# A change to a kernel

A Trainium2 kernel in Tile for eight cores. Each change is traced through the code before it is run; then its result is given, and at the end why.

## The inputs

From the reference program:

~~~python
kernel_name = 'mk_vit_tower_cls_d1_tok_img768_r4_731d1c'
~~~

The reference program's inputs, by name, type and shape, before any split over the cores:

~~~text
x: bfloat16 [32, 64, 64, 3]
cls_tok: bfloat16 [1, 1, 192]
L0_tok_W0: bfloat16 [192, 192]
L0_tok_b0: bfloat16 [192]
L0_tok_W1: bfloat16 [768, 192]
L0_tok_b1: bfloat16 [192]
L0_tok_W2: bfloat16 [3072, 192]
L0_tok_b2: bfloat16 [192]
L0_attn_Wq: bfloat16 [192, 512]
L0_attn_Wk: bfloat16 [192, 512]
L0_attn_Wv: bfloat16 [192, 768]
L0_attn_Wrk: bfloat16 [32, 512]
L0_attn_r_w_bias: bfloat16 [8, 64]
L0_attn_r_r_bias: bfloat16 [8, 64]
L0_attn_Wo: bfloat16 [768, 192]
L0_attn_bo: bfloat16 [192]
L0_ffn_in_weight: bfloat16 [768, 192]
L0_ffn_in_bias: bfloat16 [768]
L0_ffn_out_weight: bfloat16 [768, 192]
~~~

## The kernel

This version passes the check below.

~~~python
import numpy as np
import ml_dtypes
from concourse import mybir
AF = mybir.ActivationFunctionType
ALU = mybir.AluOpType
AX = mybir.AxisListType
BF = mybir.dt.bfloat16
F32 = mybir.dt.float32
T = 85
NTOK = 340
HT = 170
EPS = 1e-5
def input_shard_spec():
    return {"x": (("core_a", "core_b", "hbm"), None, None, None)}
def _positional(pos):
    nb = 16
    pow_rate = np.exp(np.log(T + 1) / nb).astype(np.float32)
    widths = pow_rate ** np.arange(1, nb + 1, dtype=np.float32) - np.float32(1.0)
    emb = (widths[None, :] > np.abs(pos)[:, None]).astype(np.float32)
    return np.concatenate([emb, np.sign(pos)[:, None] * emb], axis=-1)
NBIG = 176
C_ID, C_BIG, C_MASK = 0, 128, 128 + NBIG
NCONST = 128 + NBIG + 88
def _consts():
    c = np.zeros((128, NCONST), np.float32)
    c[:, C_ID:C_ID + 128] = np.eye(128)
    for j in range(4):
        u = np.arange(NBIG, dtype=np.float32) - 84 - j
        c[j * 32:(j + 1) * 32, C_BIG:C_BIG + NBIG] = _positional(u).T
        c[j * 32:(j + 1) * 32, C_MASK:C_MASK + 88] = (np.arange(88) % 4 == j)[None, :]
    ind = np.zeros((4, 4, T), np.float32)
    ind[0, :, 1:65] = 1
    ind[1, :, 65:81] = 1
    ind[2, :, 81:85] = 1
    ind[3, :, 0] = 1
    return c.astype(ml_dtypes.bfloat16), ind.reshape(4, NTOK).astype(ml_dtypes.bfloat16)
def kernel(tc, ins, outs):
    nc = tc.nc
    A = {k: v[:] for k, v in ins.items()}
    out = outs[0][:]
    cn, ind_np = _consts()
    cdram = nc.inline_tensor(cn, name="consts")
    idram = nc.inline_tensor(ind_np, name="indic")
    mm, tr = nc.tensor.matmul, nc.tensor.transpose
    act, dve, pool = nc.scalar, nc.vector, nc.gpsimd
    with tc.sbuf_pool(name="w", bufs=1) as wp, tc.psum_pool(name="ps", bufs=4) as pp:
        cur = [0]
        def ps(dt=F32):
            return pp.tile([128, 512 if dt == F32 else 1024], dt, name=f"ps{cur[0]}", tag=f"ps{cur[0]}")
        def sb(shape, name, dt=BF):
            return wp.tile(shape, dt, name=name)
        x_sb = sb([32, 1536], "x_sb")
        nc.sync.dma_start(out=x_sb[:], in_=A["x"].flatten().rearrange("(p f) -> p f", p=32))
        cst = sb([128, NCONST], "cst")
        nc.scalar.dma_start(out=cst[:], in_=cdram[:])
        w0 = sb([96, 2, 192], "w0")
        nc.sync.dma_start(out=w0[:], in_=A["L0_tok_W0"].rearrange("(p e) d -> p e d", e=2))
        w1 = sb([96, 2, 4, 192], "w1")
        nc.sync.dma_start(out=w1[:], in_=A["L0_tok_W1"].rearrange("(r p e) d -> p r e d", r=2, e=4))
        rows = sb([4, 192], "rows")
        for i, nm in enumerate(("L0_tok_b0", "L0_tok_b1", "L0_tok_b2")):
            nc.gpsimd.dma_start(out=rows[i:i + 1, :], in_=A[nm].unsqueeze(0))
        nc.gpsimd.dma_start(out=rows[3:4, :], in_=A["cls_tok"][0])
        indc = sb([4, NTOK], "indc")
        nc.scalar.dma_start(out=indc[:], in_=idram[:])
        wq_raw = sb([96, 2, 512], "wq_raw")
        nc.sync.dma_start(out=wq_raw[:], in_=A["L0_attn_Wq"].rearrange("(e p) d -> p e d", e=2))
        wrk = sb([32, 512], "wrk")
        nc.sync.dma_start(out=wrk[:], in_=A["L0_attn_Wrk"])
        w2 = []
        for q in range(4):
            t = sb([96, 8, 192], f"w2_{q}")
            nc.sync.dma_start(out=t[:], in_=A["L0_tok_W2"][q * 768:(q + 1) * 768, :].rearrange("(p e) d -> p e d", e=8))
            w2.append(t)
        wqs = sb([97, 2, 512], "wqs")
        nc.gpsimd.dma_start(out=wqs[96:97, 1, :], in_=A["L0_attn_r_w_bias"].flatten().unsqueeze(0))
        rrb = sb([4, 128], "rrb")
        nc.gpsimd.dma_start(out=rrb[:], in_=A["L0_attn_r_r_bias"].rearrange("(c h) k -> c (h k)", c=4))
        wk = sb([96, 2, 512], "wk")
        nc.sync.dma_start(out=wk[:], in_=A["L0_attn_Wk"].rearrange("(e p) d -> p e d", e=2))
        wv = sb([96, 2, 768], "wv")
        nc.sync.dma_start(out=wv[:], in_=A["L0_attn_Wv"].rearrange("(e p) d -> p e d", e=2))
        win = sb([128, 6, 192], "win")
        nc.sync.dma_start(out=win[:], in_=A["L0_ffn_in_weight"].rearrange("(p j) d -> p j d", j=6))
        wo = sb([128, 6, 192], "wo")
        nc.sync.dma_start(out=wo[:], in_=A["L0_attn_Wo"].rearrange("(p j) d -> p j d", j=6))
        wout = sb([128, 6, 192], "wout")
        nc.sync.dma_start(out=wout[:], in_=A["L0_ffn_out_weight"].rearrange("(p j) d -> p j d", j=6))
        bo = sb([1, 192], "bo")
        nc.gpsimd.dma_start(out=bo[:], in_=A["L0_attn_bo"].unsqueeze(0))
        inb = sb([97, 768], "inb")
        nc.gpsimd.dma_start(out=inb[96:97, :], in_=A["L0_ffn_in_bias"].unsqueeze(0))
        ident = cst[:, C_ID:C_ID + 128]
        mask = cst[:, C_MASK:C_MASK + T]
        ones = sb([128, HT], "ones")
        dve.memset(ones[:], 1.0)
        cm = sb([96, 2, 96], "cm")
        dve.memset(cm[:, 1, :], -1.0)
        dve.tensor_scalar(cm[:, 0, :], cst[0:96, 0:96], 192.0, -1.0, ALU.mult, ALU.add)
        epsb = sb([128, 2], "epsb", F32)
        dve.memset(epsb[:, 0:1], EPS)
        dve.memset(epsb[:, 1:2], -float(np.log(192.0)))
        act.preload_act_table_set("natural_log_exp_and_others")
        gblk, xn, xn2, v = [], [], [], []
        for h in range(2):
            g = sb([128, 22, 4, 16], f"gblk{h}")
            pool.memset(g[:, 21], 0.0)
            gblk.append(g)
            a = sb([97, 2, HT], f"xn{h}")
            pool.memset(a[96:97, 1, :], 1.0)
            xn.append(a)
            a = sb([97, 2, HT], f"xn2{h}")
            pool.memset(a[96:97, 1, :], 1.0)
            xn2.append(a)
            vv = []
            for b in range(2):
                a = sb([T, 8, 97], f"v{h}{b}")
                pool.memset(a[:, :, 96:97], 1.0)
                vv.append(a)
            v.append(vv)
        warm = sb([128, 512], "warm")
        dve.memset(warm[:], 0.0)
        wps = ps()
        for i in range(9):
            mm(wps[:], warm[:, 0:128], warm[:], start=True, stop=True)
        xts = []
        for (E, NW) in ((2, 8), (4, 4), (8, 2)):
            xs = sb([32, NW, 8, 192 // NW], f"xs{E}")
            dve.tensor_copy(xs[:], x_sb[:].rearrange("q (ph nw c) -> q nw ph c", ph=8, nw=NW))
            xv = xs[:].rearrange("q nw ph c -> q nw (ph c)").rearrange("q nw (i e) -> q nw i e", e=E)
            p = ps(BF)
            for e in range(E):
                for nw in range(NW):
                    o = (e * NW + nw) * 32
                    tr(p[0:96, o:o + 32], xv[:, nw, :, e], ident[0:32, 0:32])
            t = sb([96, E, NW, 4, 8], f"xt{E}")
            dve.tensor_copy(t[:].rearrange("p e w b n -> p (e w b n)"), p[0:96, 0:512])
            xts.append(t)
        x8t, x16t, x32t = xts
        h1 = sb([96, 2, NTOK], "h1")
        pe_ = []
        for e in range(2):
            p = ps()
            d = slice(e * 96, (e + 1) * 96)
            tk = p[0:96, 0:NTOK].rearrange("p (b t) -> p b t", b=4)
            mm(p[0:96, 0:NTOK], rows[:, d], indc[:], start=True, stop=False, skip_group_check=True)
            o8 = tk[:, :, 1:65].rearrange("p b (n w) -> p b n w", n=8)
            for k in range(2):
                mm(o8, w0[:, k, d], x8t[:, k].rearrange("p w b n -> p b n w"), start=False, stop=False, skip_group_check=True)
            pe_.append((p, tk, d))
        for e in range(2):
            p, tk, d = pe_[e]
            o16 = tk[:, :, 65:81].rearrange("p b (n w) -> p b n w", n=4)
            for r in range(2):
                for k in range(4):
                    rhs = x16t[:, k].rearrange("p w b (n r) -> p r b n w", r=2)[:, r]
                    mm(o16, w1[:, r, k, d], rhs, start=False, stop=False, skip_group_check=True)
        cur[0] = 1
        dve.tensor_scalar_mul(wqs[0:96], wq_raw[:], 0.125)
        wqt = sb([128, 4, 193], "wqt")
        wrkt = sb([128, 4, 32], "wrkt")
        p = ps(BF)
        for c in range(4):
            for e in range(2):
                tr(p[:, c * 192 + e * 96:c * 192 + (e + 1) * 96], wqs[0:96, e, c * 128:(c + 1) * 128], ident[0:96, 0:96])
        tr(p[:, 768:772], rrb[:], ident[0:4, 0:4])
        for c in range(4):
            tr(p[:, 800 + c * 32:832 + c * 32], wrk[:, c * 128:(c + 1) * 128], ident[0:32, 0:32])
        dve.tensor_copy(wqt[:, :, 0:192], p[:, 0:768].rearrange("p (c d) -> p c d", c=4))
        dve.tensor_copy(wqt[:, :, 192], p[:, 768:772])
        dve.tensor_copy(wrkt[:].rearrange("p c f -> p (c f)"), p[:, 800:928])
        cw = sb([97, 2, 2, 4, 128], "cw")
        for par in range(2):
            rs = slice(par * 64, par * 64 + 64)
            for e in range(2):
                p = ps()
                M = 96 + e
                for hh in range(4):
                    mm(p[0:M, hh * 128:(hh + 1) * 128], wqt[rs, hh, e * 96:e * 96 + M],
                       wrkt[rs, hh, :].unsqueeze(1).to_broadcast([64, 4, 32]),
                       start=(hh == 0), stop=(hh == 3), skip_group_check=True)
                act.activation(cw[0:M, e, par].rearrange("p h f -> p (h f)"), p[0:M, 0:512], AF.Copy)
        for q in range(4):
            for e in range(2):
                p, tk, d = pe_[e]
                o32 = tk[:, :, 81:85].rearrange("p b (n w) -> p b n w", n=2)
                for k in range(8):
                    rhs = x32t[:, k].rearrange("p w b (n q) -> p q b n w", q=4)[:, q]
                    mm(o32, w2[q][:, k, d], rhs, start=False, stop=(q == 3 and k == 7), skip_group_check=True)
        for e in range(2):
            dve.tensor_copy(h1[:, e, :], pe_[e][0][0:96, 0:NTOK])
        wint = sb([97, 2, 6, 128], "wint")
        pool.tensor_copy(wint[96:97, 1].rearrange("o j p -> o p j"), inb[96:97, :].rearrange("o (p j) -> o p j", j=6))
        for e in range(2):
            p = ps(BF)
            for j in range(6):
                tr(p[0:96, j * 128:(j + 1) * 128], win[:, j, e * 96:(e + 1) * 96], ident)
            dve.tensor_copy(wint[0:96, e].rearrange("p j q -> p (j q)"), p[0:96, 0:768])
        def layernorm(src, dst, h):
            p = ps()
            for eo in range(2):
                for ei in range(2):
                    mm(p[0:96, eo * HT:(eo + 1) * HT], cm[:, 0 if ei == eo else 1, :], src[ei],
                       start=(eo == 0 and ei == 0), stop=(ei == 1), skip_group_check=True)
            sq = sb([96, 2 * HT], f"sq{h}_{dst.name}")
            act.activation(sq[:], p[0:96, 0:2 * HT], AF.Square)
            vp = ps()
            for e in range(2):
                mm(vp[0:96, 0:HT], ones[0:96, 0:96], sq[:, e * HT:(e + 1) * HT], start=(e == 0), stop=(e == 1))
            lnv = sb([96, HT], f"ln{h}_{dst.name}", F32)
            act.activation(lnv[:], vp[0:96, 0:HT], AF.Ln, bias=epsb[0:96, 0:1], scale=1.0 / 192.0 ** 3)
            rstd = sb([96, HT], f"rs{h}_{dst.name}", F32)
            act.activation(rstd[:], lnv[:], AF.Exp, bias=epsb[0:96, 1:2], scale=-0.5)
            dve.tensor_tensor(dst[0:96], p[0:96, 0:2 * HT].rearrange("p (e t) -> p e t", e=2),
                              rstd[:].unsqueeze(1).to_broadcast([96, 2, HT]), op=ALU.mult)
        fin = [sb([T, 2, 192], f"fin{h}") for h in range(2)]
        every = [sb([T, 8, 384], f"every{h}") for h in range(2)]
        h2s, ots = [], []
        def attention(h):
            cur[0] = h
            ts = slice(h * HT, (h + 1) * HT)
            xh = xn[h]
            layernorm([h1[:, 0, ts], h1[:, 1, ts]], xh, h)
            K = (96, 97)
            gb = gblk[h]
            for hh in range(4):
                p = ps()
                for par in range(2):
                    for e in range(2):
                        mm(p[:, par * HT:(par + 1) * HT],
                           cw[0:K[e], e, par, hh, :],
                           xh[0:K[e], e, :], start=(par == 0 and e == 0), stop=(e == 1), skip_group_check=True)
                o = gb[:].rearrange("p a j (b r c) -> p (a j) b r c", b=2, r=2)[:, 0:T, :, :, hh].rearrange("p t b r -> p r b t")
                dve.tensor_tensor(o, p[:, 0:2 * HT].rearrange("p (r b t) -> p r b t", r=2, b=2),
                                  mask.unsqueeze(1).unsqueeze(1).to_broadcast([128, 2, 2, T]), op=ALU.mult)
            qt = sb([128, 4, HT], f"qt{h}")
            kt = sb([128, 4, HT], f"kt{h}")
            for (w, dst, isq) in ((wqs, qt, True), (wk, kt, False)):
                for cp in range(2):
                    p = ps()
                    for c2 in range(2):
                        c = cp * 2 + c2
                        for e in range(2):
                            kk = K[e] if isq else 96
                            mm(p[:, c2 * HT:(c2 + 1) * HT], w[0:kk, e, c * 128:(c + 1) * 128], xh[0:kk, e, :],
                               start=(c2 == 0 and e == 0), stop=(e == 1), skip_group_check=True)
                    act.activation(dst[:, cp * 2:cp * 2 + 2, :].rearrange("p c t -> p (c t)"), p[:, 0:2 * HT], AF.Copy)
            relt = sb([T, 16, T], f"relt{h}")
            for g0 in range(0, 22, 8):
                g1 = min(22, g0 + 8)
                p = ps()
                for a in range(g0, g1):
                    mm(p[0:T, (a - g0) * 64:(a - g0 + 1) * 64], cst[:, C_BIG + 84 - 4 * a:C_BIG + 84 - 4 * a + T],
                       gb[:, a].rearrange("p j n -> p (j n)"), start=(a == g0), stop=(a == g1 - 1), skip_group_check=True)
                t0, t1 = 4 * g0, min(T, 4 * g1)
                dve.tensor_copy(relt[:, :, t0:t1], p[0:T, 0:(t1 - t0) * 16].rearrange("s (t n) -> s n t", n=16))
            for b in range(2):
                for g in range(2):
                    p = ps()
                    for e in range(2):
                        mm(p[0:T, 0:384], xh[0:96, e, b * T:(b + 1) * T], wv[:, e, g * 384:(g + 1) * 384], start=(e == 0), stop=(e == 1))
                    act.activation(v[h][b][:, g * 4:(g + 1) * 4, 0:96], p[0:T, 0:384].rearrange("p (n v) -> p n v", n=4), AF.Copy)
            negm = sb([T, 16], f"negm{h}")
            pt = sb([T, 16, T], f"pt{h}")
            o_sb = sb([T, 2, 8, 96], f"o{h}")
            ot = sb([128, 6, HT], f"ot{h}")
            ots.append(ot)
            rec = sb([T, 16], f"rec{h}", F32)
            for b in range(2):
                bt = slice(b * T, (b + 1) * T)
                lp = [ps(), ps()]
                for par in range(2):
                    rs = slice(par * 64, par * 64 + 64)
                    for hh in range(4):
                        mm(lp[par][0:T, hh * T:(hh + 1) * T], qt[rs, hh, bt], kt[rs, hh, bt], start=(hh == 0), stop=False, skip_group_check=True)
                for par in range(2):
                    for hh in range(4):
                        i = b * 8 + par * 4 + hh
                        mm(lp[par][0:T, hh * T:(hh + 1) * T], relt[:, i, :], ident[0:T, 0:T], start=False, stop=(hh == 3), skip_group_check=True)
                    i = b * 8 + par * 4
                    dve.tensor_reduce(negm[:, i:i + 4], lp[par][0:T, 0:4 * T].rearrange("p (n s) -> p n s", n=4), axis=AX.X, op=ALU.max, negate=True)
                lt = [ps(), ps()]
                for par in range(2):
                    i = b * 8 + par * 4
                    mm(lt[par][0:T, 0:4 * T], ident[0:T, 0:T], relt[:, i:i + 4, :].rearrange("p n t -> p (n t)"), start=True, stop=False, skip_group_check=True)
                for par in range(2):
                    rs = slice(par * 64, par * 64 + 64)
                    for hh in range(4):
                        mm(lt[par][0:T, hh * T:(hh + 1) * T], kt[rs, hh, bt], qt[rs, hh, bt], start=False, stop=False, skip_group_check=True)
                for par in range(2):
                    for hh in range(4):
                        i = b * 8 + par * 4 + hh
                        mm(lt[par][0:T, hh * T:(hh + 1) * T], negm[:, i:i + 1].to_broadcast([T, T]), ident[0:T, 0:T], start=False, stop=(hh == 3), skip_group_check=True)
                    i = b * 8 + par * 4
                    act.activation(pt[:, i:i + 4, :].rearrange("p n t -> p (n t)"), lt[par][0:T, 0:4 * T], AF.Exp)
                for par in range(2):
                    p = ps()
                    for hh in range(4):
                        i = b * 8 + par * 4 + hh
                        mm(p[0:T, hh * 97:(hh + 1) * 97], pt[:, i, :], v[h][b][:, 2 * hh + par, :], start=(hh == 0), stop=(hh == 3), skip_group_check=True)
                    i = b * 8 + par * 4
                    pv = p[0:T, 0:388].rearrange("p (n v) -> p n v", n=4)
                    dve.reciprocal(rec[:, i:i + 4], pv[:, :, 96])
                    dve.tensor_tensor(o_sb[:, b].rearrange("p (n r) v -> p n r v", r=2)[:, :, par, :], pv[:, :, 0:96],
                                      rec[:, i:i + 4].unsqueeze(2).to_broadcast([T, 4, 96]), op=ALU.mult)
                p = ps(BF)
                ov = o_sb[:, b].rearrange("p n v -> p (n v)").rearrange("p (q c) -> p q c", c=6)
                for c in range(6):
                    tr(p[:, c * 86:c * 86 + T], ov[:, :, c], ident[0:T, 0:T])
                dve.tensor_copy(ot[:, :, bt], p[:, 0:516].rearrange("p (c t) -> p c t", c=6)[:, :, 0:T])
            p = ps()
            for e in range(2):
                d = slice(e * 96, (e + 1) * 96)
                po = p[0:96, e * HT:(e + 1) * HT]
                mm(po, bo[:, d], ones[0:1, 0:HT], start=(e == 0), stop=False, skip_group_check=True)
                for c in range(6):
                    mm(po, wo[:, c, d], ot[:, c, :], start=False, stop=(c == 5), skip_group_check=True)
            h2 = sb([96, 2, HT], f"h2{h}")
            dve.tensor_tensor(h2[:], p[0:96, 0:2 * HT].rearrange("p (e t) -> p e t", e=2), h1[:, :, ts], op=ALU.add)
            h2s.append(h2)
            layernorm([h2[:, 0, :], h2[:, 1, :]], xn2[h], h)
        def ffn(h):
            cur[0] = h
            K = (96, 97)
            gl = sb([128, 6, HT], f"gl{h}")
            for g in range(2):
                p = ps()
                for j3 in range(3):
                    j = g * 3 + j3
                    for e in range(2):
                        mm(p[:, j3 * HT:(j3 + 1) * HT], wint[0:K[e], e, j, :], xn2[h][0:K[e], e, :], start=(j3 == 0 and e == 0), stop=(e == 1), skip_group_check=True)
                act.activation(gl[:, g * 3:g * 3 + 3, :].rearrange("p j t -> p (j t)"), p[:, 0:3 * HT], AF.Gelu)
            p = ps()
            for r in range(2):
                for e in range(2):
                    mm(p[0:T, r * 192 + e * 96:r * 192 + (e + 1) * 96], h2s[h][:, e, :].rearrange("p (t r) -> p r t", r=2)[:, r, :], ident[0:96, 0:96],
                       start=(r == 0 and e == 0), stop=False, skip_group_check=True)
                for j in range(6):
                    mm(p[0:T, r * 192:(r + 1) * 192], gl[:, j, :].rearrange("p (t r) -> p r t", r=2)[:, r, :], wout[:, j, :],
                       start=False, stop=(j == 5), skip_group_check=True)
            dve.tensor_copy(fin[h][:].rearrange("p r d -> p (r d)"), p[0:T, 0:384])
        attention(0)
        attention(1)
        ffn(0)
        ffn(1)
        with tc.collective(replica_groups=[list(range(8))], shared_outs=[every[0][:], every[1][:]], sems=2) as cc:
            for h in range(2):
                inc = cc.remote_dma_broadcast_einops(every[h][:], fin[h][:].rearrange("p r d -> p (r d)"), remote_sem=cc.sems[h], repeat="R p f -> S p R f")
            for h in range(2):
                cc.wait_inc(cc.sems[h], inc, acquire=[every[h][:]])
        for h in range(2):
            dst = out.rearrange("b t d -> (b t) d").rearrange("(q h p r) d -> h p q (r d)", q=8, h=2, r=2)[h]
            nc.sync.dma_start(out=dst, in_=every[h][:])
~~~

## The check

Each version is built for the chip and then run in the instruction-level simulator with its race detector on. The run must end, and the outputs must be finite and agree with the reference within bounds. A version can fail by a data race, a semaphore race, a deadlock, NaN or inf, wrong values, a read of memory that it has not written, or a refusal by the build. The simulator fills memory that was never written with NaN and refuses most reads of bytes that still belong to an earlier tile. Tile gives a tile its slot at its first write; tiles of one tag take their slots in the order in which the code first writes them, while other ready work may be reordered; a deadlock over slots is found when the kernel is built.

## Change 1, to the kernel above

~~~diff
--- before.py
+++ after.py
@@ -49,33 +49,33 @@
             return pp.tile([128, 512 if dt == F32 else 1024], dt, name=f"ps{cur[0]}", tag=f"ps{cur[0]}")
         def sb(shape, name, dt=BF):
             return wp.tile(shape, dt, name=name)
-        x_sb = sb([32, 1536], "x_sb")
-        nc.sync.dma_start(out=x_sb[:], in_=A["x"].flatten().rearrange("(p f) -> p f", p=32))
+        x_sb = sb([64, 768], "x_sb")
+        nc.sync.dma_start(out=x_sb[:], in_=A["x"].flatten().rearrange("(p f) -> p f", p=64))
         cst = sb([128, NCONST], "cst")
         nc.scalar.dma_start(out=cst[:], in_=cdram[:])
         w0 = sb([96, 2, 192], "w0")
-        nc.sync.dma_start(out=w0[:], in_=A["L0_tok_W0"].rearrange("(p e) d -> p e d", e=2))
-        w1 = sb([96, 2, 4, 192], "w1")
-        nc.sync.dma_start(out=w1[:], in_=A["L0_tok_W1"].rearrange("(r p e) d -> p r e d", r=2, e=4))
+        nc.sync.dma_start(out=w0[:], in_=A["L0_tok_W0"].rearrange("(k p) d -> p k d", k=2))
+        w1 = sb([96, 8 * 192 + 32], "w1")
+        nc.scalar.dma_start(out=w1[:, 0:1536].rearrange("p (g f) -> p g f", g=4),
+                            in_=A["L0_tok_W1"].rearrange("(g p e) d -> p g (e d)", g=4, e=2))
+        wq = sb([97, 2, 512], "wq")
+        nc.sync.dma_start(out=wq[0:96], in_=A["L0_attn_Wq"].rearrange("(e p) d -> p e d", e=2))
         rows = sb([4, 192], "rows")
         for i, nm in enumerate(("L0_tok_b0", "L0_tok_b1", "L0_tok_b2")):
             nc.gpsimd.dma_start(out=rows[i:i + 1, :], in_=A[nm].unsqueeze(0))
         nc.gpsimd.dma_start(out=rows[3:4, :], in_=A["cls_tok"][0])
+        wrk = sb([32, 512], "wrk")
+        nc.scalar.dma_start(out=wrk[:], in_=A["L0_attn_Wrk"])
         indc = sb([4, NTOK], "indc")
         nc.scalar.dma_start(out=indc[:], in_=idram[:])
-        wq_raw = sb([96, 2, 512], "wq_raw")
-        nc.sync.dma_start(out=wq_raw[:], in_=A["L0_attn_Wq"].rearrange("(e p) d -> p e d", e=2))
-        wrk = sb([32, 512], "wrk")
-        nc.sync.dma_start(out=wrk[:], in_=A["L0_attn_Wrk"])
-        w2 = []
+        nc.gpsimd.dma_start(out=wq[96:97, 1, :], in_=A["L0_attn_r_w_bias"].flatten().unsqueeze(0))
+        rb = sb([8, 128], "rb")
+        nc.gpsimd.dma_start(out=rb[0:4], in_=A["L0_attn_r_r_bias"].rearrange("(c h) k -> c (h k)", c=4))
+        nc.gpsimd.dma_start(out=rb[4:8], in_=A["L0_attn_r_w_bias"].rearrange("(c h) k -> c (h k)", c=4))
+        w2 = sb([128, 24 * 192 + 32], "w2")
         for q in range(4):
-            t = sb([96, 8, 192], f"w2_{q}")
-            nc.sync.dma_start(out=t[:], in_=A["L0_tok_W2"][q * 768:(q + 1) * 768, :].rearrange("(p e) d -> p e d", e=8))
-            w2.append(t)
-        wqs = sb([97, 2, 512], "wqs")
-        nc.gpsimd.dma_start(out=wqs[96:97, 1, :], in_=A["L0_attn_r_w_bias"].flatten().unsqueeze(0))
-        rrb = sb([4, 128], "rrb")
-        nc.gpsimd.dma_start(out=rrb[:], in_=A["L0_attn_r_r_bias"].rearrange("(c h) k -> c (h k)", c=4))
+            nc.sync.dma_start(out=w2[:, q * 1152:(q + 1) * 1152].rearrange("p (g f) -> p g f", g=2),
+                              in_=A["L0_tok_W2"][q * 768:(q + 1) * 768, :].rearrange("(g p e) d -> p g (e d)", g=2, e=3))
         wk = sb([96, 2, 512], "wk")
         nc.sync.dma_start(out=wk[:], in_=A["L0_attn_Wk"].rearrange("(e p) d -> p e d", e=2))
         wv = sb([96, 2, 768], "wv")
@@ -92,16 +92,23 @@
         nc.gpsimd.dma_start(out=inb[96:97, :], in_=A["L0_ffn_in_bias"].unsqueeze(0))
         ident = cst[:, C_ID:C_ID + 128]
         mask = cst[:, C_MASK:C_MASK + T]
-        ones = sb([128, HT], "ones")
+        warm = sb([128, 512], "warm")
+        dve.memset(warm[:], 0.0)
+        ones = sb([128, 128], "ones")
         dve.memset(ones[:], 1.0)
-        cm = sb([96, 2, 96], "cm")
-        dve.memset(cm[:, 1, :], -1.0)
-        dve.tensor_scalar(cm[:, 0, :], cst[0:96, 0:96], 192.0, -1.0, ALU.mult, ALU.add)
-        epsb = sb([128, 2], "epsb", F32)
-        dve.memset(epsb[:, 0:1], EPS)
-        dve.memset(epsb[:, 1:2], -float(np.log(192.0)))
+        epsb = sb([128, 1], "epsb", F32)
+        dve.memset(epsb[:], EPS * 192.0 * 192.0)
         act.preload_act_table_set("natural_log_exp_and_others")
-        gblk, xn, xn2, v = [], [], [], []
+        xs8 = sb([64, 768 + 32], "xs8")
+        xs16 = sb([64, 768 + 64], "xs16")
+        xs32 = sb([64, 768], "xs32")
+        dve.memset(xs8[:, 768:], 0.0)
+        dve.memset(xs16[:, 768:], 0.0)
+        dve.memset(w1[:, 1536:], 0.0)
+        dve.memset(w2[:, 24 * 192:], 0.0)
+        wz = sb([128, 4, 2, 128], "wz")
+        pool.memset(wz[:], 0.0)
+        gblk, xn, xn2, v, kzs = [], [], [], [], []
         for h in range(2):
             g = sb([128, 22, 4, 16], f"gblk{h}")
             pool.memset(g[:, 21], 0.0)
@@ -112,90 +119,114 @@
             a = sb([97, 2, HT], f"xn2{h}")
             pool.memset(a[96:97, 1, :], 1.0)
             xn2.append(a)
+            kz = sb([128, 4, 2, HT], f"kz{h}")
+            pool.memset(kz[0:64, :, 1], 0.0)
+            pool.memset(kz[64:128, :, 0], 0.0)
+            kzs.append(kz)
             vv = []
             for b in range(2):
                 a = sb([T, 8, 97], f"v{h}{b}")
                 pool.memset(a[:, :, 96:97], 1.0)
                 vv.append(a)
             v.append(vv)
-        warm = sb([128, 512], "warm")
-        dve.memset(warm[:], 0.0)
+        cur[0] = 1
         wps = ps()
-        for i in range(9):
-            mm(wps[:], warm[:, 0:128], warm[:], start=True, stop=True)
-        xts = []
-        for (E, NW) in ((2, 8), (4, 4), (8, 2)):
-            xs = sb([32, NW, 8, 192 // NW], f"xs{E}")
-            dve.tensor_copy(xs[:], x_sb[:].rearrange("q (ph nw c) -> q nw ph c", ph=8, nw=NW))
-            xv = xs[:].rearrange("q nw ph c -> q nw (ph c)").rearrange("q nw (i e) -> q nw i e", e=E)
-            p = ps(BF)
-            for e in range(E):
-                for nw in range(NW):
-                    o = (e * NW + nw) * 32
-                    tr(p[0:96, o:o + 32], xv[:, nw, :, e], ident[0:32, 0:32])
-            t = sb([96, E, NW, 4, 8], f"xt{E}")
-            dve.tensor_copy(t[:].rearrange("p e w b n -> p (e w b n)"), p[0:96, 0:512])
-            xts.append(t)
-        x8t, x16t, x32t = xts
+        def warmup(n, N=512):
+            for _ in range(n):
+                mm(wps[:, 0:N], warm[:, 0:128], warm[:, 0:N], start=True, stop=True)
+        warmup(6)
+        xv = x_sb[:].rearrange("q (ph f) -> q ph f", ph=4)
+        dve.tensor_copy(xs8[:, 0:768].rearrange("q (w ph c) -> q w ph c", w=8, ph=4), xv.rearrange("q ph (w c) -> q w ph c", w=8))
+        dve.tensor_copy(xs16[:, 0:768].rearrange("q (w ph c) -> q w ph c", w=4, ph=4), xv.rearrange("q ph (w c) -> q w ph c", w=4))
+        dve.tensor_copy(xs32[:].rearrange("q (w ph c) -> q w ph c", w=2, ph=4), xv.rearrange("q ph (w c) -> q w ph c", w=2))
+        x8t = sb([96, 8, 64], "x8t")
+        x16t = sb([96, 2, 4, 4, 4, 2, 2], "x16t")
+        x32t = sb([128, 3, 2, 4, 2, 4, 2], "x32t")
+        i64 = ident[0:64, 0:64]
+        p = ps(BF)
+        for w in range(8):
+            tr(p[:, w * 64:(w + 1) * 64], xs8[:, w * 96:w * 96 + 128], i64)
+        dve.tensor_copy(x8t[:].rearrange("p w f -> p (w f)"), p[0:96, 0:512])
+        p = ps(BF)
+        for e in range(2):
+            for w in range(4):
+                o = (e * 4 + w) * 64
+                tr(p[:, o:o + 64], xs16[:, w * 192 + e:w * 192 + e + 255:2], i64)
+        dve.tensor_copy(x16t[:].rearrange("p e w b n r k -> p (e w b n r k)"), p[0:96, 0:512])
+        p = ps(BF)
+        for e in range(3):
+            for w in range(2):
+                o = (e * 2 + w) * 64
+                tr(p[:, o:o + 64], xs32[:, w * 384 + e:w * 384 + e + 382:3], i64)
+        act.activation(x32t[:].rearrange("p e w b n q k -> p (e w b n q k)"), p[:, 0:384], AF.Copy)
+        cur[0] = 0
         h1 = sb([96, 2, NTOK], "h1")
         pe_ = []
         for e in range(2):
             p = ps()
             d = slice(e * 96, (e + 1) * 96)
-            tk = p[0:96, 0:NTOK].rearrange("p (b t) -> p b t", b=4)
-            mm(p[0:96, 0:NTOK], rows[:, d], indc[:], start=True, stop=False, skip_group_check=True)
-            o8 = tk[:, :, 1:65].rearrange("p b (n w) -> p b n w", n=8)
-            for k in range(2):
-                mm(o8, w0[:, k, d], x8t[:, k].rearrange("p w b n -> p b n w"), start=False, stop=False, skip_group_check=True)
-            pe_.append((p, tk, d))
+            pe_.append((p, p[:, 0:NTOK].rearrange("p (b t) -> p b t", b=4), d))
         for e in range(2):
             p, tk, d = pe_[e]
-            o16 = tk[:, :, 65:81].rearrange("p b (n w) -> p b n w", n=4)
-            for r in range(2):
-                for k in range(4):
-                    rhs = x16t[:, k].rearrange("p w b (n r) -> p r b n w", r=2)[:, r]
-                    mm(o16, w1[:, r, k, d], rhs, start=False, stop=False, skip_group_check=True)
+            mm(p[0:96, 0:NTOK], rows[:, d], indc[:], start=True, stop=False, skip_group_check=True)
+        for e in range(2):
+            p, tk, d = pe_[e]
+            o8 = tk[0:96, :, 1:65].rearrange("p b (n w) -> p b n w", n=8)
+            for k in range(2):
+                mm(o8, w0[:, k, d], x8t[:].rearrange("p w (b n k) -> p k b n w", b=4, k=2)[:, k], start=False, stop=False, skip_group_check=True)
+        for r in range(2):
+            for k in range(2):
+                for c in range(2):
+                    for e in range(2):
+                        p, tk, d = pe_[e]
+                        o16 = tk[0:96, :, 65:81].rearrange("p b (n w) -> p b n w", n=4)
+                        wi = ((r * 2 + k) * 2 + c) * 192 + e * 96
+                        mm(o16, w1[:, wi:wi + 96], x16t[:, c, :, :, :, r, k].rearrange("p w b n -> p b n w"),
+                           start=False, stop=False, skip_group_check=True)
         cur[0] = 1
-        dve.tensor_scalar_mul(wqs[0:96], wq_raw[:], 0.125)
-        wqt = sb([128, 4, 193], "wqt")
-        wrkt = sb([128, 4, 32], "wrkt")
+        cm = sb([96, 2, 96], "cm")
+        dve.memset(cm[:, 1, :], -1.0)
+        dve.tensor_scalar(cm[:, 0, :], cst[0:96, 0:96], 192.0, -1.0, ALU.mult, ALU.add)
+        dve.tensor_scalar_mul(wq[96:97, 1, :], wq[96:97, 1, :], 8.0)
         p = ps(BF)
         for c in range(4):
-            for e in range(2):
-                tr(p[:, c * 192 + e * 96:c * 192 + (e + 1) * 96], wqs[0:96, e, c * 128:(c + 1) * 128], ident[0:96, 0:96])
-        tr(p[:, 768:772], rrb[:], ident[0:4, 0:4])
-        for c in range(4):
-            tr(p[:, 800 + c * 32:832 + c * 32], wrk[:, c * 128:(c + 1) * 128], ident[0:32, 0:32])
-        dve.tensor_copy(wqt[:, :, 0:192], p[:, 0:768].rearrange("p (c d) -> p c d", c=4))
-        dve.tensor_copy(wqt[:, :, 192], p[:, 768:772])
-        dve.tensor_copy(wrkt[:].rearrange("p c f -> p (c f)"), p[:, 800:928])
-        cw = sb([97, 2, 2, 4, 128], "cw")
+            tr(p[:, c * 32:c * 32 + 32], wrk[:, c * 128:(c + 1) * 128], ident[0:32, 0:32])
+        tr(p[:, 128:136], rb[:], ident[0:8, 0:8])
         for par in range(2):
             rs = slice(par * 64, par * 64 + 64)
-            for e in range(2):
-                p = ps()
-                M = 96 + e
-                for hh in range(4):
-                    mm(p[0:M, hh * 128:(hh + 1) * 128], wqt[rs, hh, e * 96:e * 96 + M],
-                       wrkt[rs, hh, :].unsqueeze(1).to_broadcast([64, 4, 32]),
-                       start=(hh == 0), stop=(hh == 3), skip_group_check=True)
-                act.activation(cw[0:M, e, par].rearrange("p h f -> p (h f)"), p[0:M, 0:512], AF.Copy)
+            dve.tensor_copy(wz[rs, :, par, :].rearrange("p h (j f) -> p h j f", j=4),
+                            p[rs, 0:128].rearrange("p (h f) -> p h f", h=4).unsqueeze(2).to_broadcast([64, 4, 4, 32]))
+        rbt = sb([128, 8], "rbt", F32)
+        dve.tensor_copy(rbt[:], p[:, 128:136])
+        dif = sb([128, 4], "dif", F32)
+        dve.tensor_tensor(dif[:], rbt[:, 0:4], rbt[:, 4:8], op=ALU.subtract)
+        cur[0] = 0
         for q in range(4):
-            for e in range(2):
-                p, tk, d = pe_[e]
-                o32 = tk[:, :, 81:85].rearrange("p b (n w) -> p b n w", n=2)
-                for k in range(8):
-                    rhs = x32t[:, k].rearrange("p w b (n q) -> p q b n w", q=4)[:, q]
-                    mm(o32, w2[q][:, k, d], rhs, start=False, stop=(q == 3 and k == 7), skip_group_check=True)
-        for e in range(2):
-            dve.tensor_copy(h1[:, e, :], pe_[e][0][0:96, 0:NTOK])
+            for k in range(2):
+                for c in range(3):
+                    for e in range(2):
+                        p, tk, d = pe_[e]
+                        o32 = tk[0:96, :, 81:85].rearrange("p b (n w) -> p b n w", n=2)
+                        wi = ((q * 2 + k) * 3 + c) * 192 + e * 96
+                        mm(o32, w2[:, wi:wi + 96], x32t[:, c, :, :, :, q, k].rearrange("p w b n -> p b n w"),
+                           start=False, stop=(q == 3 and k == 1 and c == 2), skip_group_check=True)
+        for h in range(2):
+            for e in range(2):
+                dve.tensor_copy(h1[:, e, h * HT:(h + 1) * HT], pe_[e][0][0:96, h * HT:(h + 1) * HT])
+        cur[0] = 1
         wint = sb([97, 2, 6, 128], "wint")
-        pool.tensor_copy(wint[96:97, 1].rearrange("o j p -> o p j"), inb[96:97, :].rearrange("o (p j) -> o p j", j=6))
-        for e in range(2):
-            p = ps(BF)
-            for j in range(6):
-                tr(p[0:96, j * 128:(j + 1) * 128], win[:, j, e * 96:(e + 1) * 96], ident)
-            dve.tensor_copy(wint[0:96, e].rearrange("p j q -> p (j q)"), p[0:96, 0:768])
+        boc = sb([96, 2], "boc", F32)
+        def late_prep():
+            pool.tensor_copy(wint[96:97, 1].rearrange("o j p -> o p j"), inb[96:97, :].rearrange("o (p j) -> o p j", j=6))
+            for e in range(2):
+                p = ps(BF)
+                for j in range(6):
+                    tr(p[0:96, j * 128:(j + 1) * 128], win[:, j, e * 96:(e + 1) * 96], ident)
+                if e == 1:
+                    for f in range(2):
+                        tr(p[0:96, 768 + 2 * f:769 + 2 * f], bo[:, f * 96:(f + 1) * 96], ident[0:1, 0:1])
+                    dve.tensor_copy(boc[:], p[0:96, 768:772:2])
+                act.activation(wint[0:96, e].rearrange("p j q -> p (j q)"), p[0:96, 0:768], AF.Copy)
         def layernorm(src, dst, h):
             p = ps()
             for eo in range(2):
@@ -203,14 +234,14 @@
                     mm(p[0:96, eo * HT:(eo + 1) * HT], cm[:, 0 if ei == eo else 1, :], src[ei],
                        start=(eo == 0 and ei == 0), stop=(ei == 1), skip_group_check=True)
             sq = sb([96, 2 * HT], f"sq{h}_{dst.name}")
-            act.activation(sq[:], p[0:96, 0:2 * HT], AF.Square)
+            act.activation(sq[:], p[0:96, 0:2 * HT], AF.Square, scale=float(192.0 ** -0.5))
             vp = ps()
             for e in range(2):
                 mm(vp[0:96, 0:HT], ones[0:96, 0:96], sq[:, e * HT:(e + 1) * HT], start=(e == 0), stop=(e == 1))
+            rstd = sb([96, HT], f"rs{h}_{dst.name}", F32)
             lnv = sb([96, HT], f"ln{h}_{dst.name}", F32)
-            act.activation(lnv[:], vp[0:96, 0:HT], AF.Ln, bias=epsb[0:96, 0:1], scale=1.0 / 192.0 ** 3)
-            rstd = sb([96, HT], f"rs{h}_{dst.name}", F32)
-            act.activation(rstd[:], lnv[:], AF.Exp, bias=epsb[0:96, 1:2], scale=-0.5)
+            act.activation(lnv[:], vp[0:96, 0:HT], AF.Ln, bias=epsb[0:96, 0:1])
+            act.activation(rstd[:], lnv[:], AF.Exp, scale=-0.5)
             dve.tensor_tensor(dst[0:96], p[0:96, 0:2 * HT].rearrange("p (e t) -> p e t", e=2),
                               rstd[:].unsqueeze(1).to_broadcast([96, 2, HT]), op=ALU.mult)
         fin = [sb([T, 2, 192], f"fin{h}") for h in range(2)]
@@ -223,28 +254,37 @@
             layernorm([h1[:, 0, ts], h1[:, 1, ts]], xh, h)
             K = (96, 97)
             gb = gblk[h]
+            kz = kzs[h]
+            qt = sb([128, 4, HT], f"qt{h}")
+            qr = sb([128, 4, HT], f"qr{h}")
+            for cp in range(2):
+                p = ps()
+                for c2 in range(2):
+                    c = cp * 2 + c2
+                    for e in range(2):
+                        mm(p[:, c2 * HT:(c2 + 1) * HT], wq[0:K[e], e, c * 128:(c + 1) * 128], xh[0:K[e], e, :],
+                           start=(c2 == 0 and e == 0), stop=(e == 1), skip_group_check=True)
+                for c2 in range(2):
+                    c = cp * 2 + c2
+                    act.activation(qr[:, c, :], p[:, c2 * HT:(c2 + 1) * HT], AF.Identity, bias=dif[:, c:c + 1], scale=0.125)
+                act.activation(qt[:, cp * 2:cp * 2 + 2, :].rearrange("p c t -> p (c t)"), p[:, 0:2 * HT], AF.Copy, scale=0.125)
+            for cp in range(2):
+                p = ps()
+                for c2 in range(2):
+                    c = cp * 2 + c2
+                    for e in range(2):
+                        mm(p[:, c2 * HT:(c2 + 1) * HT], wk[:, e, c * 128:(c + 1) * 128], xh[0:96, e, :],
+                           start=(c2 == 0 and e == 0), stop=(e == 1), skip_group_check=True)
+                for par in range(2):
+                    rs = slice(par * 64, par * 64 + 64)
+                    act.activation(kz[rs, cp * 2:cp * 2 + 2, par, :], p[rs, 0:2 * HT].rearrange("p (c t) -> p c t", c=2), AF.Copy)
             for hh in range(4):
                 p = ps()
                 for par in range(2):
-                    for e in range(2):
-                        mm(p[:, par * HT:(par + 1) * HT],
-                           cw[0:K[e], e, par, hh, :],
-                           xh[0:K[e], e, :], start=(par == 0 and e == 0), stop=(e == 1), skip_group_check=True)
-                o = gb[:].rearrange("p a j (b r c) -> p (a j) b r c", b=2, r=2)[:, 0:T, :, :, hh].rearrange("p t b r -> p r b t")
+                    mm(p[:, par * HT:(par + 1) * HT], wz[:, hh, par, :], qr[:, hh, :], start=(par == 0), stop=True, skip_group_check=True)
+                o = gb[:].rearrange("p a j (b c r) -> p (a j) b c r", b=2, r=2)[:, 0:T, :, hh, :].rearrange("p t b r -> p r b t")
                 dve.tensor_tensor(o, p[:, 0:2 * HT].rearrange("p (r b t) -> p r b t", r=2, b=2),
                                   mask.unsqueeze(1).unsqueeze(1).to_broadcast([128, 2, 2, T]), op=ALU.mult)
-            qt = sb([128, 4, HT], f"qt{h}")
-            kt = sb([128, 4, HT], f"kt{h}")
-            for (w, dst, isq) in ((wqs, qt, True), (wk, kt, False)):
-                for cp in range(2):
-                    p = ps()
-                    for c2 in range(2):
-                        c = cp * 2 + c2
-                        for e in range(2):
-                            kk = K[e] if isq else 96
-                            mm(p[:, c2 * HT:(c2 + 1) * HT], w[0:kk, e, c * 128:(c + 1) * 128], xh[0:kk, e, :],
-                               start=(c2 == 0 and e == 0), stop=(e == 1), skip_group_check=True)
-                    act.activation(dst[:, cp * 2:cp * 2 + 2, :].rearrange("p c t -> p (c t)"), p[:, 0:2 * HT], AF.Copy)
             relt = sb([T, 16, T], f"relt{h}")
             for g0 in range(0, 22, 8):
                 g1 = min(22, g0 + 8)
@@ -269,39 +309,33 @@
             for b in range(2):
                 bt = slice(b * T, (b + 1) * T)
                 lp = [ps(), ps()]
-                for par in range(2):
-                    rs = slice(par * 64, par * 64 + 64)
-                    for hh in range(4):
-                        mm(lp[par][0:T, hh * T:(hh + 1) * T], qt[rs, hh, bt], kt[rs, hh, bt], start=(hh == 0), stop=False, skip_group_check=True)
-                for par in range(2):
-                    for hh in range(4):
-                        i = b * 8 + par * 4 + hh
-                        mm(lp[par][0:T, hh * T:(hh + 1) * T], relt[:, i, :], ident[0:T, 0:T], start=False, stop=(hh == 3), skip_group_check=True)
-                    i = b * 8 + par * 4
-                    dve.tensor_reduce(negm[:, i:i + 4], lp[par][0:T, 0:4 * T].rearrange("p (n s) -> p n s", n=4), axis=AX.X, op=ALU.max, negate=True)
+                for g in range(2):
+                    for c in range(2):
+                        mm(lp[g][0:T, c * HT:(c + 1) * HT].rearrange("p (r s) -> p r s", r=2), qt[:, 2 * g + c, bt], kz[:, 2 * g + c, :, bt],
+                           start=(c == 0), stop=False, skip_group_check=True)
+                    i = b * 8 + g * 4
+                    for n in range(4):
+                        mm(lp[g][0:T, n * T:(n + 1) * T], relt[:, i + n, :], ident[0:T, 0:T], start=False, stop=(n == 3), skip_group_check=True)
+                    dve.tensor_reduce(negm[:, i:i + 4], lp[g][0:T, 0:4 * T].rearrange("p (n s) -> p n s", n=4), axis=AX.X, op=ALU.max, negate=True)
                 lt = [ps(), ps()]
-                for par in range(2):
-                    i = b * 8 + par * 4
-                    mm(lt[par][0:T, 0:4 * T], ident[0:T, 0:T], relt[:, i:i + 4, :].rearrange("p n t -> p (n t)"), start=True, stop=False, skip_group_check=True)
-                for par in range(2):
-                    rs = slice(par * 64, par * 64 + 64)
-                    for hh in range(4):
-                        mm(lt[par][0:T, hh * T:(hh + 1) * T], kt[rs, hh, bt], qt[rs, hh, bt], start=False, stop=False, skip_group_check=True)
-                for par in range(2):
-                    for hh in range(4):
-                        i = b * 8 + par * 4 + hh
-                        mm(lt[par][0:T, hh * T:(hh + 1) * T], negm[:, i:i + 1].to_broadcast([T, T]), ident[0:T, 0:T], start=False, stop=(hh == 3), skip_group_check=True)
-                    i = b * 8 + par * 4
-                    act.activation(pt[:, i:i + 4, :].rearrange("p n t -> p (n t)"), lt[par][0:T, 0:4 * T], AF.Exp)
-                for par in range(2):
+                for g in range(2):
+                    i = b * 8 + g * 4
+                    mm(lt[g][0:T, 0:4 * T], ident[0:T, 0:T], relt[:, i:i + 4, :].rearrange("p n t -> p (n t)"), start=True, stop=False, skip_group_check=True)
+                    for n in range(4):
+                        mm(lt[g][0:T, n * T:(n + 1) * T], kz[:, 2 * g + n // 2, n % 2, bt], qt[:, 2 * g + n // 2, bt], start=False, stop=False, skip_group_check=True)
+                for g in range(2):
+                    i = b * 8 + g * 4
+                    for n in range(4):
+                        mm(lt[g][0:T, n * T:(n + 1) * T], negm[:, i + n:i + n + 1].to_broadcast([T, T]), ident[0:T, 0:T], start=False, stop=(n == 3), skip_group_check=True)
+                    act.activation(pt[:, i:i + 4, :].rearrange("p n t -> p (n t)"), lt[g][0:T, 0:4 * T], AF.Exp)
+                for g in range(2):
                     p = ps()
-                    for hh in range(4):
-                        i = b * 8 + par * 4 + hh
-                        mm(p[0:T, hh * 97:(hh + 1) * 97], pt[:, i, :], v[h][b][:, 2 * hh + par, :], start=(hh == 0), stop=(hh == 3), skip_group_check=True)
-                    i = b * 8 + par * 4
+                    i = b * 8 + g * 4
+                    for n in range(4):
+                        mm(p[0:T, n * 97:(n + 1) * 97], pt[:, i + n, :], v[h][b][:, g * 4 + n, :], start=(n == 0), stop=(n == 3), skip_group_check=True)
                     pv = p[0:T, 0:388].rearrange("p (n v) -> p n v", n=4)
                     dve.reciprocal(rec[:, i:i + 4], pv[:, :, 96])
-                    dve.tensor_tensor(o_sb[:, b].rearrange("p (n r) v -> p n r v", r=2)[:, :, par, :], pv[:, :, 0:96],
+                    dve.tensor_tensor(o_sb[:, b, g * 4:g * 4 + 4, :], pv[:, :, 0:96],
                                       rec[:, i:i + 4].unsqueeze(2).to_broadcast([T, 4, 96]), op=ALU.mult)
                 p = ps(BF)
                 ov = o_sb[:, b].rearrange("p n v -> p (n v)").rearrange("p (q c) -> p q c", c=6)
@@ -311,12 +345,11 @@
             p = ps()
             for e in range(2):
                 d = slice(e * 96, (e + 1) * 96)
-                po = p[0:96, e * HT:(e + 1) * HT]
-                mm(po, bo[:, d], ones[0:1, 0:HT], start=(e == 0), stop=False, skip_group_check=True)
                 for c in range(6):
-                    mm(po, wo[:, c, d], ot[:, c, :], start=False, stop=(c == 5), skip_group_check=True)
+                    mm(p[0:96, e * HT:(e + 1) * HT], wo[:, c, d], ot[:, c, :], start=(e == 0 and c == 0), stop=(c == 5), skip_group_check=True)
             h2 = sb([96, 2, HT], f"h2{h}")
-            dve.tensor_tensor(h2[:], p[0:96, 0:2 * HT].rearrange("p (e t) -> p e t", e=2), h1[:, :, ts], op=ALU.add)
+            for e in range(2):
+                dve.scalar_tensor_tensor(h2[:, e, :], p[0:96, e * HT:(e + 1) * HT], boc[:, e:e + 1], h1[:, e, ts], op0=ALU.add, op1=ALU.add)
             h2s.append(h2)
             layernorm([h2[:, 0, :], h2[:, 1, :]], xn2[h], h)
         def ffn(h):
@@ -340,6 +373,7 @@
                        start=False, stop=(j == 5), skip_group_check=True)
             dve.tensor_copy(fin[h][:].rearrange("p r d -> p (r d)"), p[0:T, 0:384])
         attention(0)
+        late_prep()
         attention(1)
         ffn(0)
         ffn(1)
~~~

### Trace

1. The diff, in its order.
- Loads: `x_sb` becomes [64, 768]. `w0` is read as `(k p)`. `w1` is [96, 1568] and `w2` one [128, 4640] tile, both regrouped. `wq` replaces `wq_raw` and `wqs`, and `rb` [8, 128] replaces `rrb`.
- Constants: `ones` shrinks to [128, 128], `epsb` to [128, 1], and `cm` is built later. New zeroed buffers are the pads of `xs8`, `xs16`, `w1` and `w2`, then `wz` and `kz0/1`.
- Patches: transposes become 64 partitions wide and give `x8t`, `x16t`, `x32t`. `wps` moves to tag `ps1`.
- Embedding loops take new weight indices.
- Preparation: `cw`, `wqt` and `wrkt` go. `wz`, `rbt` and `dif` come.
- The `wint` block moves into `late_prep()`, which also writes the new `boc` [96, 2]. The call stands between `attention(0)` and `attention(1)`.
- Layernorm scales change.
- Attention uses `qr`, `kz` and natural head order. The `bo` matmul is replaced by `scalar_tensor_tensor` with `boc`.

2. Do the strided transposes leave their buffers? `xs8[:, w * 96:w * 96 + 128]` at w=0 covers 0..127, at w=3 covers 288..415, at w=7 covers 672..799 of 800. The 32 pad columns are zeroed by `dve.memset(xs8[:, 768:], 0.0)`. `xs16` at w=3, e=1 begins at 577 and ends before 832, the tile's width, with 128 elements. `xs32` at w=1, e=2 runs 386 to 768 by 3, 128 elements. All reads are inside and written.

3. Do the patch rows meet the right weight rows? One core's x is 64·768 = 49152 values, four images of 64 rows of 192. A partition now holds four image rows, so the index is (b, n, k) with 4·8·2 = 64 for 8-pixel patches. One half patch is 4·24 = 96 values, and `w0` with `(k p)` gives rows k·96+p, which agrees. For 16 pixels a quarter is 4·48 = 192 = 96·2. `w1` has g = 2r+k, and column g·384 + c·192 equals `((r * 2 + k) * 2 + c) * 192`. The last trip is wi = 7·192+96 = 1440, ending at 1536. For 32 pixels a group is 4·96 = 384 = 128·3. The last wi is 23·192+96 = 4512, ending at 4608. The indexing holds.

4. PSUM slots: each of `ps0` and `ps1` has four one-bank slots, eight in all. `wps` and the three transposed tiles take `ps1`. The two embedding tiles take `ps0` and are released after the `h1` copies. No tile of `ps0` is asked for between. No cycle shows here.

5. Is the bias algebra of the queries consistent? `wq[96:97, 1, :]` is multiplied by 8 and the evacuation by 0.125, so `qt` = q/8 + r_w. `qr` adds `dif` = r_r − r_w, giving q/8 + r_r. `rb` rows 0..3 are r_r and 4..7 r_w, transposed to columns 128..135. `rbt[:, 0:4]` minus `rbt[:, 4:8]` matches. `wz` is zeroed for both halves and filled at `wz[rs, :, par, :]`, so each parity contracts only its own 64 rows.

6. Head order: the write to `gb` is now `(b c r)` with hh as c, giving index b·8 + 2·hh + par, the natural head. Logits for g=1, n=3 use `kz[:, 3, 1]`, head 7, and `v` index `g * 4 + n` = 7. `o_sb[:, b, g * 4:g * 4 + 4, :]` is natural too. `kz` zero halves are memset on `kz[0:64, :, 1]` and `kz[64:128, :, 0]`, and the copies fill the other halves. In the `wz` matmuls par=1 has `start=False` in columns 170..339. The par=0 start cleared that bank's bits, so par=1 overwrites, as the Trainium skill's PSUM page states. This holds.

7. Layernorm: p = 192·d. Square with scale 192^-0.5 summed gives 192²·var, and the bias EPS·192² matches. The Exp with −0.5 gives 1/(192·std), and the product with p is d/std. Correct.

8. Who writes `boc` before its first read? The tile is created by `boc = sb([96, 2], "boc", F32)`, without a write. The only write in the file is `dve.tensor_copy(boc[:], p[0:96, 768:772:2])` inside `late_prep`. Its only reader is `dve.scalar_tensor_tensor(h2[:, e, :], p[0:96, e * HT:(e + 1) * HT], boc[:, e:e + 1], h1[:, e, ts], ...)` inside `attention`.

9. Run the calls in order: `attention(0)`, `late_prep()`, `attention(1)`. `def late_prep():` itself issues nothing. In the first trip, h=0, e=0, the instruction reads `boc[:, 0:1]`, and e=1 reads `boc[:, 1:2]`. At that point no instruction has written any byte of `boc`. The copy that fills it is issued afterwards.

10. Could scheduling rescue it by moving the write forward? Dependencies are tracked from the order in which the code issues accesses. A later write to bytes that an earlier instruction reads is a write after read, so it is ordered behind the read. The h=0 reads therefore always precede the write. For h=1 the write lies before the read, so only the first half is hit. A slot is given at a first write, and `boc` has none yet when it is read.

11. The other parts of `late_prep`: `wint` is read only in `ffn`, called after, so its move is harmless. `cur[0]` is 0 there, so its two tiles come from `ps0` in order. The transposes of `bo` land at columns 768 and 770. A lone 2-byte slot is paired with zero in its 4-byte word, at 769 and 771, which the `768:772:2` read skips. `boc` is fp32 [96, 1], a legal per-partition scalar, and only one tensor input of that instruction is in PSUM.

12. Remaining shrunken constants: `ones` is read as [0:96, 0:96] only, since the matmul with `ones[0:1, 0:HT]` is gone. `epsb[:, 1:2]` has no reader left.

13. Weighing: one fault, met on every schedule, since program order fixes the read of `boc` in `attention(0)` ahead of its only write. The bytes were never written, so the first failure forecast is the refused read, before any NaN from it could reach an output. A builder refusal over a tile read with no slot is the nearest alternative. The forecast is a read of unwritten memory.

Verdict before the run: it reads memory that it has not written, or goes out of bounds (chance of passing: 3 in 100).

### Result

The version read memory that it had not written, or went out of bounds.

~~~text
concourse.bass_interp.WorkerFailure: Worker process crashed during simulation: 1 (exit code 1), 2 (exit code 1), 3 (exit code 1), 4 (exit code 1), 5 (exit code 1), 6 (exit code 1), 7 (exit code 1), 8 (exit code 1)
Worker 1 raised RuntimeError: Attempt to read data for sbuf tensor boc_319 (id: 50) accessed memory that's uninitialized
(The other workers' errors are in this exception's `raised`, and on stderr.)
~~~

## Trying a fix

Steps 8 to 10 found this fault. The message's sbuf tensor `boc_319` is the `boc` of `boc = sb([96, 2], "boc", F32)`, refused as uninitialized when `attention(0)` reads it before `late_prep` has run. All eight workers crashed; the printed error is worker 1's.

~~~diff
--- before.py
+++ after.py
@@ -217,4 +217,8 @@
         wint = sb([97, 2, 6, 128], "wint")
         boc = sb([96, 2], "boc", F32)
+        p = ps(BF)
+        for f in range(2):
+            tr(p[0:96, 2 * f:2 * f + 1], bo[:, f * 96:(f + 1) * 96], ident[0:1, 0:1])
+        dve.tensor_copy(boc[:], p[0:96, 0:4:2])
         def late_prep():
             pool.tensor_copy(wint[96:97, 1].rearrange("o j p -> o p j"), inb[96:97, :].rearrange("o (p j) -> o p j", j=6))
@@ -223,8 +227,4 @@
                 for j in range(6):
                     tr(p[0:96, j * 128:(j + 1) * 128], win[:, j, e * 96:(e + 1) * 96], ident)
-                if e == 1:
-                    for f in range(2):
-                        tr(p[0:96, 768 + 2 * f:769 + 2 * f], bo[:, f * 96:(f + 1) * 96], ident[0:1, 0:1])
-                    dve.tensor_copy(boc[:], p[0:96, 768:772:2])
                 act.activation(wint[0:96, e].rearrange("p j q -> p (j q)"), p[0:96, 0:768], AF.Copy)
         def layernorm(src, dst, h):
~~~

Both columns of `boc` are now written before either call of `attention`, while the `wint` work stays between the calls. The added tile is the sixth of `ps1` and takes one of four slots whose earlier users all finish without it, so no slot cycle is expected. Columns 0 and 2 keep each single-element transpose in its own 4-byte word. The remaining risk is a wrong value or race in attention that the early stop hid; the recount of indices found none. Chance of passing: 88 in 100.

The patched version passed the check.

The run confirms that `boc` is written before both readers and that the race or wrong value feared in the forecast did not appear; the patched version was not run on a chip. The patch cures the fault. It gives up the late place of the two `bo` transposes and takes one more PSUM tile, while the `wint` work stays late. Calling `late_prep()` before `attention(0)` would also put the write before both readers, but would move all of that work; that version was not run.

## Why change 1 failed

The rule is that dependencies follow the order in which the code issues accesses, so a write issued after a read of the same bytes stays behind it. It comes from the tracing in step 10, and the runs bear it out. A chip would be harmed too: the first half would add whatever bytes lie at `boc` in place of `L0_attn_bo`. Before the change, the bias came through `mm(po, bo[:, d], ones[0:1, 0:HT], ...)`, from a `bo` loaded by an earlier DMA.

The trace in hindsight. Steps 8 to 10 decided it, and they hold. The result settles the alternative left open in step 13: the build accepted the read, and the simulator refused it.

Step 4 is incomplete. Its "`wps` and the three transposed tiles take `ps1`" leaves out a fifth `ps1` tile, that of the `wrk` and `rb` transposes, which reuses a slot. The patched version has that tile as well and adds a sixth, and it was built and passed. Step 11 also calls `boc` [96, 1]; the tile is [96, 2], and only the slice `boc[:, e:e + 1]` is [96, 1], so its conclusion stands.

To carry over. When a change moves preparation into a helper function, list every tile the helper writes and check that its call is issued before the first reader that needs those values, including readers in an earlier call of a function used per half.
